# A change to a kernel

A Trainium2 kernel in raw Bass. Each change is traced through the code before it is run; then its result is given, and at the end why.

## The inputs

The reference program's inputs, by name, type and shape:

~~~text
x: float32 [6250, 64]
src: int32 [206250]
dst: int32 [206250]
edge_weight: float32 [206250]
L0_gnn_W1_rel: float32 [64, 64]
L0_gnn_W1_root: float32 [64, 64]
L0_gnn_b1: float32 [64]
L0_gnn_W2_rel: float32 [64, 64]
L0_gnn_W2_root: float32 [64, 64]
L0_gnn_b2: float32 [64]
L1_gnn_Qw0: float32 [64, 64]
L1_gnn_Qb0: float32 [64]
L1_gnn_Ww0: float32 [64, 128]
L1_gnn_Wb0: float32 [64]
L1_gnn_Qw1: float32 [64, 64]
L1_gnn_Qb1: float32 [64]
L1_gnn_Ww1: float32 [64, 128]
L1_gnn_Wb1: float32 [64]
L2_gnn_W1: float32 [64, 64]
L2_gnn_b1: float32 [64]
L2_gnn_W2: float32 [64, 64]
L2_gnn_b2: float32 [64]
L3_gnn_W1: float32 [128, 64]
L3_gnn_b1: float32 [64]
L3_gnn_W2: float32 [64, 64]
L3_gnn_b2: float32 [64]
~~~

## The kernel

This version passes the check below. Parts that the changes do not touch are left out, as marked.

~~~python
import numpy as np
import concourse.bass as bass
from concourse import mybir
from concourse.alu_op_type import AluOpType as ALU
F32, I32, BF16 = mybir.dt.float32, mybir.dt.int32, mybir.dt.bfloat16
ACT = mybir.ActivationFunctionType
AX = mybir.AxisListType
PE_ENGINE, ACT_ENGINE, DVE_ENGINE = (
    mybir.EngineType.PE, mybir.EngineType.Activation, mybir.EngineType.DVE)
P = 128
N_NODES, N_EDGES, D = 6250, 206250, 64
BLOCKS = -(-N_NODES // P)
COLS = -(-N_EDGES // P)
G, SLOTS = 8, 4
ROUND = G * SLOTS
TILES = -(-(COLS + BLOCKS) // ROUND) * ROUND
# ... lines 17 to 21 left out
TCH = TILES // P
BANK = 512
PER_BANK, ACC = 7, 72
NBANK = BLOCKS // PER_BANK
LAST_PLACE = (NBANK - 1) * BANK + (PER_BANK - 1) * ACC
ROW = D + 1
PAD_NODE, PAD_LOW = 8191, 200.0
CH = 4
CHUNKS = 2 * NBANK
# ... lines 31 to 37 left out
CAP = 64
HALVES = P // CAP
WPB = P // HALVES
NWIN = BLOCKS * WPB
WCH = -(-NWIN // P)
PAIRS = WCH * HALVES
CW = BLOCKS + 1
WG, OCT = 4, 16
# ... lines 46 to 53 left out
HOTS, PSETS, FETCHES = 3, 3, 3
WRONGS = WCH * P * P - N_EDGES
X3 = 3 * D
# ... lines 57 to 65 stand in the diff
ROWS = ["c1", "c2", "w0", "w1", "bi1", "bi2", "e1"]
class Steps:
    def __init__(self, engine, sem):
        self.engine, self.sem, self.n = engine, sem, 0
# ... lines 70 to 81 left out
def build(nc, x_in, src_in, dst_in, w_in, edges_in, halves_in, firsts_in, coarse_in, mats_in, rows_in, qb_in, e2b_in, out):
    from contextlib import ExitStack
    ctx = ExitStack()
    with ctx:
        def tensors_of(scope):
            return lambda name, shape, dt=F32: scope.enter_context(nc.sbuf_tensor(name, shape, dt))
        def sem(name):
            return ctx.enter_context(nc.semaphore(name))
        def dram(name, shape, dt=F32):
            return nc.dram_tensor(name, shape, dt, kind="Internal").ap()
        tables = [dram(f"table{k}", [P * BLOCKS, D]) for k in range(2)]
        low_d = dram("low_d", [TILES, P])
        place_d = dram("place_d", [3, TCH, P], I32)
# ... lines 95 to 101 stand in the diff
        row_iota = sb("row_iota", [P, P])
        part_iota = sb("part_iota", [P, 1])
        block_iota = sb("block_iota", [P, BK])
        tile_iota = sb("tile_iota", [P, TCH])
        ident = sb("ident", [P, P])
# ... lines 107 to 111 left out
        bi_stack = sb("bi_stack", [P, D])
        edge_w = sb("edge_w", [D, 2, D])
# ... lines 114 to 119 stand in the diff
        stat = sb("stat", [P, 4, BLOCKS])
        xT = sb("xT", [P, 3, BANK])
        qT = sb("qT", [P, 2, BANK])
        scope = ExitStack()
        with scope:
# ... lines 125 to 133 left out
            before_first = sb("before_first", [P, PAIRS])
            row_of = sb("row_of", [P, PAIRS, 2], I32)
            fetch = sb("fetch", [P, FETCHES, 2, HALVES, 3, CAP], I32)
# ... lines 137 to 142 stand in the diff
            weight_w = sb("weight_w", [P, 2, P])
            left_w = sb("left_w", [P, P])
# ... lines 145 to 147 left out
            w_line = sb("w_line", [P, 2, LINE])
# ... lines 149 to 152 left out
            before = sb("before", [P, P])
# ... lines 154 to 183 left out
        half = wide[:, :].bitcast(BF16)
# ... lines 185 to 199 left out
        with scope:
            sb = tensors_of(scope)
            tab = sb("tab", [P, 2, BLOCKS * X3 // 2])
            sums_d = sb("sums_d", [P, 2 * PER_BANK, ROW])
# ... lines 204 to 223 left out
            ends_t = sb("ends_t", [P, 2, 2, P])
            stream = sb("stream", [P, STREAMS, LINE])
        d_started = pairs_d[:, :, :, :].rearrange("p a b f -> p (a b f)")[:, 0:TCH * (BLOCKS - 1)]\
            .rearrange("p (c b) -> p c b", c=TCH)
        d_bits = rest[:, :, :, :].rearrange("p a b f -> p (a b f)").bitcast(I32).rearrange("p (k e) -> p k e", k=4)
        ends = qT[:, 0, :].rearrange("p (a k e) -> p a k e", a=2, k=2)
# ... lines 230 to 235 stand in the diff
            return acc[:, k * BANK:(k + 1) * BANK]
        def by_node(t):
# ... lines 238 to 253 left out
        line_stored = [sem(f"line_stored{s}") for s in range(2)]
# ... lines 255 to 258 left out
        dense_sums, dense_out = sem("dense_sums"), sem("dense_out")
# ... lines 260 to 267 left out
        dve_step, dve_node_step, pool_step = sem("dve_step"), sem("dve_node_step"), sem("pool_step")
# ... lines 269 to 282 left out
        streamed = [sem(f"streamed{s}") for s in range(STREAMS)]
        deg_read = sem("deg_read")
        at_turned, at_laid = sem("at_turned"), sem("at_laid")
        at_stored = [sem(f"at_stored{s}") for s in range(2)]
        block_summed, block_taken = sem("block_summed"), sem("block_taken")
        counts_made, counts_summed = sem("counts_made"), sem("counts_summed")
        ends_found, ends_made, ends_turned, ends_laid = (
            sem("ends_found"), sem("ends_made"), sem("ends_turned"), sem("ends_laid"))
        ends_fetched = [sem(f"ends_fetched{s}") for s in range(2)]
        low_kept = [sem(f"low_kept{s}") for s in range(2)]
# ... lines 293 to 298 stand in the diff
        STAGE_NO = {CONV1: 0, CONV2: 1, MEAN1: 2, MEAN2: 3, TO_SRC: 4, EDGE: 5}
        ROOT_NO = {CONV2: 0, MEAN1: 4, MEAN2: 7, BY_SRC: 13, EDGE: 20}
        DEGREE_ROOT = 3
        TABLE_OF = {0: 0, 1: 1, 2: 0, 3: 1, 5: 0}
# ... lines 303 to 307 left out
        def sync_build(sp):
# ... lines 309 to 317 left out
            sp.dma_start(e2[D:ROW, :], e2b_in).then_inc(in_weights, 16)
# ... lines 319 to 325 stand in the diff
        def gpsimd_build(pool):
# ... lines 327 to 356 left out
        def vector_build(dve):
# ... lines 358 to 366 left out
            def fine_rows(b0, b1, which):
                of = slice(b0, b1)
                dve.wait_ge(fine_fetched[which], 16 * (b1 - b0))
# ... lines 370 to 376 left out
            def shape(c):
                one, two = fetch[:, c % FETCHES, 0], fetch[:, c % FETCHES, 1]
                to = shape_w[:, c % 2]
                of = node_no[:, c * HALVES:(c + 1) * HALVES].unsqueeze(2).to_broadcast([P, HALVES, CAP])
                dve.wait_ge(fetched[c % FETCHES], 32 * HALVES * (c // FETCHES + 1))
                step(v.tensor_tensor(mask[:, :, :], one[:, :, 1, :], of, ALU.is_equal))
                for k in range(2):
                    v.copy_predicated(two[:, :, k, :], mask[:, :, :], one[:, :, k, :])
                step(v.copy_predicated(two[:, :, 2, :], mask[:, :, :], one[:, :, 2, :]))
# ... lines 386 to 391 stand in the diff
                v.tensor_copy(to[:, 1], bits[:, 1])
                v.scalar_tensor_tensor(to[:, 0], wrong[:, :, :], PAD_LOW, bits[:, 0], ALU.mult, ALU.max)\
# ... lines 394 to 431 left out
            v.tensor_copy(iota_c[:, :], row_iota[:, 0:CW])
# ... lines 433 to 438 stand in the diff
            v.tensor_tensor(edge_w[:, 0, :], mat("e1a"), mat("e1b"), ALU.subtract)
# ... lines 440 to 457 left out
        def scalar_build(act):
            def lay(c):
# ... lines 460 to 464 left out
                nc.scalar.copy(weight_w[:, c % 2, :], of[:, 2, :]).then_inc(chunk_laid, 1)
            lay(0)
            for g in range(GROUPS_W):
                b, i = divmod(g, PER_BLOCK)
                if i == 0 and b >= 2:
                    act.wait_ge(line_stored[b % 2], 32 * (b // 2))
# ... lines 471 to 474 left out
                for m, line in enumerate((a_line, w_line)):
                    to = line[:, b % 2, :].rearrange("p (k h n) -> p h n k", n=WPB, h=HALVES)
                    ins = nc.scalar.copy(to[:, :, i * WG:(i + 1) * WG, :], of[:, :, :, m, 0:BLOCKS])
                ins.then_inc(group_laid, 1)
# ... lines 479 to 481 left out
        def tensor_build(pe):
            mm = nc.tensor.matmul
            def turn(c):
# ... lines 485 to 488 left out
                for h in range(HALVES):
                    rows_of, nodes = slice(h * CAP, (h + 1) * CAP), slice(h * WPB, (h + 1) * WPB)
                    for k in range(3):
                        for j in range(HALVES):
                            at = k * P + j * WPB
                            last = mm(bank(6 + c % 2)[rows_of, at:at + WPB], of[k][:, j, :], ident[:, nodes],
                                      start=True, stop=True)
                last.then_inc(chunk_turned, 1)
            pe.wait_ge(consts, 1)
            turn(0)
            for g in range(GROUPS_W):
# ... lines 500 to 516 left out
                last.then_inc(group_built, 1)
            pe.wait_ge(wrongs_summed, 1)
            mm(bank(6)[:, 0:1], ones[:, :], wrong_sum[:, 0:1], start=True, stop=True).then_inc(wrongs_total, 1)
# ... lines 520 to 530 left out
        def layer_norm(dve, node, n, part, h, own=False):
# ... lines 532 to 575 left out
        def tensor_turn(pe, layer, c, source):
# ... lines 577 to 583 left out
            last.then_inc(turned, 1)
        def tensor_q(pe, layer, c):
# ... lines 586 to 590 left out
            nc.tensor.matmul(bank(2 + q % 2)[0:D, 0:cols], mat("q0" if layer == 2 else "q1"),
                             xT[0:D, n % 3, 0:cols], start=True, stop=True).then_inc(q_sums, 1)
        def tensor_dense(pe, layer, c):
# ... lines 594 to 599 left out
            if n >= 2:
                pe.wait_ge(dense_out, n - 1)
# ... lines 602 to 618 left out
            last.then_inc(dense_sums, 1)
        def scalar_turn(act, layer, c):
# ... lines 621 to 626 left out
            nc.scalar.copy(xT[0:width, n % 3, 0:cols], bank(n % 2)[0:width, 0:cols]).then_inc(turned_out, 1)
# ... lines 628 to 635 left out
        def vector_q(dve, layer, c):
# ... lines 637 to 639 left out
            nc.vector.scalar_tensor_tensor(qT[0:D, q % 2, 0:cols], qT[0:D, q % 2, 0:cols], SLOPE,
                                           qT[0:D, q % 2, 0:cols], ALU.mult, ALU.max).then_inc(q_ready, 1)
# ... lines 642 to 884 left out
            def part_roots(edge_pass, j):
                if edge_pass == MEAN2:
                    roots(ROOT_NO[MEAN2] + 2 * j, PARTS[j])
                    roots(ROOT_NO[MEAN2] + 2 * j + 1, PARTS[j])
                elif edge_pass != CONV1:
                    roots(ROOT_NO[edge_pass] + j, PARTS[j])
# ... lines 891 to 1188 left out
        def tensor_general(pe):
# ... lines 1190 to 1197 left out
            def dense(layer, source, c0, c1):
# ... lines 1199 to 1213 left out
                pe.wait_ge(dense_out, layer * CHUNKS + c1)
# ... lines 1215 to 1223 left out
            pe.wait_ge(low_copied, TCH)
# ... lines 1225 to 1236 left out
            def convolve(edge_pass, layer):
# ... lines 1238 to 1242 left out
                columns = ROW if edge_pass in (MEAN1, MEAN2) else D
                with pe.Fori(0, ROUNDS) as i:
                    for s in range(SLOTS):
                        at = i * ROUND + s * G
                        to = blocks_of(2 if edge_pass == BY_SRC else 0, at)
# ... lines 1248 to 1250 left out
                        for t in range(G):
# ... lines 1252 to 1254 left out
                            last = mm(acc[:, bass.ds(to[t], columns)], hot[:, s, t, :],
                                      ring[:, s, t, 0:columns],
                                      start=False, stop=True, skip_group_check=True)
                        last.then_inc(group_used, 1)
# ... lines 1259 to 1273 left out
            with pe.Fori(0, ROUNDS) as i:
                for s in range(SLOTS):
# ... lines 1276 to 1278 left out
                    for t in range(G):
                        last = mm(bank(s)[:, t * D:(t + 1) * D], hotT[:, s, t * P:(t + 1) * P],
                                  y[:, bass.ds(of[t], D)], start=True, stop=True)
                    last.then_inc(group_used, 1)
            pe.wait_ge(idx_staged, (STAGE_NO[TO_SRC] + 1) * GROUPS)
            pe.wait_ge(map_loaded, 48)
            convolve(BY_SRC, 5)
# ... lines 1286 to 1301 stand in the diff
            return min(QUAD, BLOCKS - g * QUAD)
        def sync_dense(sp):
            def load(n):
                p, b = divmod(n, BLOCKS)
                if n >= STREAMS:
                    m = n - STREAMS
                    sp.wait_ge(block_summed, m + 1)
                    if m < BLOCKS:
                        sp.wait_ge(at_laid, QUADS * (m + 1))
                        sp.wait_ge(deg_read, m + 1)
                to = counts_of(n % STREAMS) if p < 2 else stream[:, n % STREAMS, :]
                sp.dma_start(to, (a_d if p < 2 else w_d)[b]).then_inc(streamed[n % STREAMS], 16)
            def store_turned(b):
                sp.wait_ge(at_laid, QUADS * (b + 1))
                line, whole = at_line[b % 2], (QUADS - 1) * QUAD * P
                sp.dma_start(at_d[0:QUADS - 1, :, b, :].rearrange("g p s -> p g s"),
                             line[:, 0:whole].rearrange("p (g s) -> p g s", g=QUADS - 1))\
                    .then_inc(at_stored[b % 2], 16)
# ... lines 1320 to 1347 stand in the diff
                    sp.wait_ge(piece_used, i - PIECE_SLOTS + 1)
                cols = quad_blocks(g) * P
                with nc.allow_non_contiguous_dma(reason="the last block's rows"):
                    sp.dma_start(pieces[:, i % PIECE_SLOTS, :].rearrange("p (d s) -> p d s", d=PIECE)[:, :, 0:cols],
                                 at_d[g, :, j * PIECE:(j + 1) * PIECE, 0:cols]).then_inc(piece_in[i % PIECE_SLOTS], 16)
            for j in range(2):
                sp.wait_ge(low_kept[j], 16 * -(-(TCH - j) // 2))
                sp.wait_ge(ends_stored[j], 16 * -(-(TCH - j) // 2))
            sp.wait_ge(map_stored, 32)
            sp.wait_ge(dense_out, CHUNKS * LAYERS)
            sp.dma_start(tables[0].rearrange("(p b) f -> p (b f)", p=P), y64(5)).then_inc(table_stored, 16)
            sp.wait_ge(table_stored, 16)
            sp.dma_start(weight[:, :], ends_d[0]).then_inc(ends_loaded, 16)
            sp.dma_start(low[:, :], ends_d[1]).then_inc(ends_loaded, 16)
# ... lines 1362 to 1366 left out
        def gpsimd_dense(pool):
            pool.wait_ge(ends_found, 1)
            for c in range(TCH):
                if c >= 2:
                    pool.wait_ge(ends_made, c - 1)
# ... lines 1372 to 1378 left out
        def scalar_dense(act):
            def roots(n, part=(0, NBANK)):
                cols = slice(part[0] * PER_BANK, part[1] * PER_BANK)
                act.wait_ge(root_in, n + 1)
                nc.scalar.activation(stat[:, 3, cols], stat[:, 2, cols], ACT.Sqrt).then_inc(root_out, 1)
            def part_roots(p, k):
                if p == MEAN2:
                    roots(ROOT_OF[p] + 2 * k, (k, k + 1))
                    roots(ROOT_OF[p] + 2 * k + 1, (k, k + 1))
                elif p != CONV1:
                    roots(ROOT_OF[p] + k, (k, k + 1))
            def part_turn(p, k):
                for c in (2 * k, 2 * k + 1):
                    scalar_turn(act, LAYER[p], c)
                if p in (CONV2, MEAN1):
                    for c in (2 * k, 2 * k + 1):
                        scalar_q(act, LAYER[p], c)
            def lay_turned(b):
                if b >= 2:
                    act.wait_ge(at_stored[b % 2], 32 * (b // 2))
                for t in range(QUADS):
                    m = b * QUADS + t
                    cols = quad_blocks(t) * P
# ... lines 1402 to 1410 stand in the diff
                    if b % PER_BANK == 0 and b > 0:
                        part_roots(p, b // PER_BANK - 1)
                    if b % PER_BANK == 1 and b > 1:
# ... lines 1414 to 1429 stand in the diff
            act.wait_ge(edge_ready, 1)
# ... lines 1431 to 1433 left out
        def vector_dense(dve):
            v = nc.vector
            node = Steps(dve, dve_node_step)
            def table_chunk(layer, c):
                b0, nb = chunk_blocks(c)
                dve.wait_ge(dense_sums, layer * CHUNKS + c + 1)
                both = bank(4 + (layer * CHUNKS + c) % 2)[:, 0:nb * P].rearrange("p (b w) -> p b w", b=nb)
                left, right = both[:, :, 0:D], both[:, :, D:]
                rv = r[:, b0 * D:(b0 + nb) * D].rearrange("p (b f) -> p b f", b=nb)
                if layer in (0, 1, 4):
                    high, mid, lowest = (x3(layer)[:, b0:b0 + nb, k * D:(k + 1) * D] for k in range(3))
                    of, left_over = rest[:, 0, 0:nb, :], rest[:, 1, 0:nb, :]
                    if layer == 4:
                        node(v.tensor_tensor(
                            of, left, dinv[:, b0:b0 + nb].unsqueeze(2).to_broadcast([P, nb, D]), ALU.mult))
                    else:
                        of = left
                    node(v.tensor_copy(high, of))
# ... lines 1452 to 1461 stand in the diff
                else:
                    name = {0: "c1", 1: "c2", 2: "w0", 3: "w1", 5: "e1"}[layer]
                    v.tensor_tensor(rv, right, bias(name, nb), ALU.add).then_inc(dense_out, 1)
            def part_table(p, k):
                for c in (2 * k, 2 * k + 1):
                    table_chunk(LAYER[p], c)
            def part_q(p, k):
                if p in (CONV2, MEAN1):
# ... lines 1470 to 1476 stand in the diff
                wide_s1 = s1.unsqueeze(2).to_broadcast([P, PER_BANK, D])
                node(v.tensor_scalar(s0, wsum, 0.0, None, ALU.is_equal))
                node(v.tensor_tensor(s0, s0, wsum, ALU.add))
# ... lines 1480 to 1490 left out
            def part_norms(p, k):
                part = (k, k + 1)
                sums_of = sums_d[:, k % 2 * PER_BANK:(k % 2 + 1) * PER_BANK, :]
                hf = h_d[:, k % 2, :]
                hv = hf.rearrange("p (j f) -> p j f", f=D)
                rf = flat(part, r[:, :])
                if p in (CONV1, CONV2):
                    node(v.tensor_tensor(hv, sums_of[:, :, 0:D], rf.rearrange("p (j f) -> p j f", f=D), ALU.add))
                    node(v.tensor_scalar(hf, hf, 0.0, None, ALU.max))
                elif p == MEAN1:
                    mean_norm(ROOT_OF[p] + k, part, sums_of, hf)
                elif p == MEAN2:
                    mean_norm(ROOT_OF[p] + 2 * k, part, sums_of, hf)
                else:
                    by = dinv[:, k * PER_BANK:(k + 1) * PER_BANK].unsqueeze(2).to_broadcast([P, PER_BANK, D])
                    node(v.tensor_tensor(hv, sums_of[:, :, 0:D], by, ALU.mult))
                    node(v.tensor_tensor(hf, hf, rf, ALU.add))
                if p in (CONV2, BY_SRC):
                    layer_norm(dve, node, ROOT_OF[p] + k, part, hf, own=True)
                elif p == MEAN2:
                    layer_norm(dve, node, ROOT_OF[p] + 2 * k + 1, part, hf, own=True)
                    xb = flat(part, x[:, :]).rearrange("p (b f) -> p b f", f=D)
# ... lines 1513 to 1526 stand in the diff
                    dve.wait_ge(deg_read, n)
                node(v.tensor_reduce(deg_b[:, :], counts_of(n % STREAMS).rearrange("p (b d) -> p b d", d=P),
                                     AX.X, ALU.add))
                v.tensor_tensor(deg[:, :], deg[:, :], deg_b[:, :], ALU.add).then_inc(deg_read, 1)
            def edge_tiles():
                starts, grows = d_shift[:, 0, :], d_shift[:, 1, :]
                begun = d_started
                block_tiles(node, d_totals, d_total, d_total_i, d_first_tile)
                tile_blocks(node, d_first_tile, begun, d_map_f)
                node(v.tensor_scalar(d_map_i[:, 1, :], d_map_f[:, :], float(D), None, ALU.mult))
                tile_places(node, d_map_f, d_total_i, d_total, d_map_i[:, 0, :]).then_inc(map_made, 1)
                node(v.tensor_tensor_scan(starts, d_totals[:, :], d_totals[:, :], 0.0, ALU.add, ALU.max))
                node(v.tensor_tensor(starts, starts, d_totals[:, :], ALU.subtract))
                node(v.scalar_tensor_tensor(starts, d_first_tile[:, :], -float(P), starts, ALU.mult, ALU.add))
                node(v.tensor_tensor(grows[:, 1:BLOCKS], starts[:, 1:BLOCKS], starts[:, 0:BLOCKS - 1],
                                     ALU.subtract))
                node(v.tensor_tensor(begun, begun,
                                     d_shift[:, 1:2, 1:BLOCKS].to_broadcast([P, TCH, BLOCKS - 1]), ALU.mult))
                node(v.tensor_reduce(edge0[:, :], begun, AX.X, ALU.add))
                node(v.scalar_tensor_tensor(edge0[:, :], tile_iota[:, :], float(P), edge0[:, :],
                                            ALU.mult, ALU.add))
                node(v.tensor_copy(edge0_i[:, :], edge0[:, :]))
                node(v.tensor_scalar(d_row_of[:, :, 0], edge0_i[:, :], 7, None, ALU.arith_shift_right))
                node(v.tensor_copy(edge0[:, :], d_row_of[:, :, 0]))
                node(v.tensor_scalar(edge0_i[:, :], edge0_i[:, :], P - 1, None, ALU.bitwise_and))
                node(v.tensor_copy(offset[:, :], edge0_i[:, :]))
                v.tensor_scalar(d_row_of[:, :, 1], edge0[:, :], 1.0, None, ALU.add).then_inc(ends_found, 1)
            def tile_ends(c):
                one, two = d_fetch[:, c % 2, 0], d_fetch[:, c % 2, 1]
                dve.wait_ge(ends_fetched[c % 2], 32 * (c // 2 + 1))
                node(v.tensor_scalar(d_mask[:, :], row_iota[:, :], offset[:, c:c + 1], None, ALU.is_ge))
                v.copy_predicated(two[:, 0, :], d_mask[:, :], one[:, 0, :])
                node(v.copy_predicated(two[:, 1, :], d_mask[:, :], one[:, 1, :]))
                s_low, s_blk, d_blk, d_low = (d_bits[:, k, :] for k in range(4))
                v.tensor_scalar(s_low, two[:, 0, :], P - 1, None, ALU.bitwise_and)
                v.tensor_scalar(s_blk, two[:, 0, :], 7, None, ALU.arith_shift_right)
                v.tensor_scalar(d_blk, two[:, 1, :], 7, None, ALU.arith_shift_right)
                node(v.tensor_scalar(d_low, two[:, 1, :], P - 1, None, ALU.bitwise_and))
                if c >= 2:
                    dve.wait_ge(ends_turned, c - 1)
                    dve.wait_ge(low_kept[c % 2], 16 * (c // 2))
                v.tensor_scalar(d_wrong[:, :], d_blk, d_map_f[:, c:c + 1], None, ALU.not_equal)
                node(v.scalar_tensor_tensor(ends[:, c % 2, 0, :], s_low, float(BLOCKS), s_blk, ALU.mult, ALU.add))
                v.tensor_scalar(ends[:, c % 2, 0, :], ends[:, c % 2, 0, :], float(P * BLOCKS - 1), None, ALU.min)
                v.scalar_tensor_tensor(ends[:, c % 2, 1, :], d_wrong[:, :], PAD_LOW, d_low, ALU.mult, ALU.max)\
                    .then_inc(ends_made, 1)
# ... lines 1573 to 1576 left out
            for c in range(CHUNKS):
                table_chunk(0, c)
# ... lines 1579 to 1609 stand in the diff
                for t in range(quad_blocks(g)):
                    of = bank((6, 2)[g % 2] + t // 2)[:, t % 2 * X3:(t % 2 + 1) * X3]
                    ins = v.tensor_reduce(sums_d[:, (g * QUAD + t) % (2 * PER_BANK), 0:D],
                                          of.rearrange("p (k f) -> p f k", k=3), AX.X, ALU.add)
                ins.then_inc(quad_taken, 1)
# ... lines 1615 to 1629 left out
        def tensor_dense_path(pe):
            mm = nc.tensor.matmul
# ... lines 1632 to 1639 left out
            def part_turn(p, k):
                pe.wait_ge(nodes_ready, NBANK * (LAYER[p] - 1) + k + 1)
                for c in (2 * k, 2 * k + 1):
                    tensor_turn(pe, LAYER[p], c, nodes_of(LAYER[p], c))
            def part_q(p, k):
                if p in (CONV2, MEAN1):
                    for c in (2 * k, 2 * k + 1):
                        tensor_q(pe, LAYER[p], c)
            def part_dense(p, k):
                for c in (2 * k, 2 * k + 1):
                    tensor_dense(pe, LAYER[p], c)
# ... lines 1651 to 1653 left out
            mm(bank(2)[:, 0:PAIRS], ones[:, :], d_counts[:, :], start=True, stop=True).then_inc(counts_summed, 1)
            for c in range(CHUNKS + 1):
                if c < CHUNKS:
                    tensor_turn(pe, 0, c, nodes_of(0, c))
# ... lines 1658 to 1676 stand in the diff
                        if b % PER_BANK == 1 and b > 1 and s == 20:
                            part_turn(p, b // PER_BANK - 1)
                        if b % PER_BANK == 1 and b > 1 and s == 34:
# ... lines 1680 to 1694 stand in the diff
                            if m >= 2:
                                pe.wait_ge(at_laid, m - 1)
                            for u in range(quad_blocks(t)):
                                s = t * QUAD + u
                                turn = mm(bank(2 + m % 2)[:, u * P:(u + 1) * P], line[:, s * P:(s + 1) * P],
                                          ident_b[:, :], start=True, stop=True)
                            turn.then_inc(at_turned, 1)
# ... lines 1702 to 1707 stand in the diff
                if g >= 2:
                    pe.wait_ge(quad_taken, g - 1)
                for j in range(PIECES):
                    i = g * PIECES + j
                    pe.wait_ge(piece_in[i % PIECE_SLOTS], 16 * (i // PIECE_SLOTS + 1))
                    for d in range(PIECE):
                        for t in range(quad_blocks(g)):
                            at = d * QUAD * P + t * P
                            first, last_one = j == 0 and d == 0, j == PIECES - 1 and d == PIECE - 1
                            last = mm(bank((6, 2)[g % 2] + t // 2)[:, t % 2 * X3:(t % 2 + 1) * X3],
                                      pieces[:, i % PIECE_SLOTS, at:at + P], x3(4)[:, j * PIECE + d, :],
                                      start=first and t % 2 == 0, stop=last_one, skip_group_check=True)
                    last.then_inc(piece_used, 1)
# ... lines 1721 to 1727 left out
            pe.wait_ge(dense_out, CHUNKS * LAYERS)
# ... lines 1729 to 1813 left out
~~~

## The check

Each version is built for the chip and then run in the instruction-level simulator with its race detector on. The run must end, and the outputs must be finite and agree with the reference within bounds. A version can fail by a data race, a semaphore race, a deadlock, NaN or inf, wrong values, a read of memory that it has not written, or a refusal by the build. The simulator fills memory that was never written with NaN and refuses most reads of bytes that still belong to an earlier tile.

## Change 1, to the kernel above

~~~diff
--- before.py
+++ after.py
@@ -57,9 +57,10 @@
 LINE = BLOCKS * P
 QUAD = 4
 QUADS = -(-BLOCKS // QUAD)
+assert TCH == QUADS
 PIECE = 7
 PIECES = BLOCKS // PIECE
-STREAMS, PIECE_SLOTS = 4, 14
+STREAMS, PIECE_SLOTS, W_SLOTS = 4, 14, 7
 assert NWIN % OCT == 0 and WPB % WG == 0 and CW % 2 == 0 and WG * 2 * CW <= BANK and HALVES == 2
 MATS = ["c1_rel", "c1_root", "c2_rel", "c2_root", "q0", "wa0", "wb0", "q1", "wa1", "wb1",
         "bi1", "bi2", "e1a", "e1b", "e2"]
@@ -95,7 +96,7 @@
         slots_d = dram("slots_d", [P * TILES, 3])
         rows_d = dram("rows_d", [P * TILES, ROW])
         a_d = dram("a_d", [BLOCKS, P, LINE], BF16)
-        w_d = dram("w_d", [BLOCKS, P, LINE])
+        w_d = dram("w_d", [QUADS, P, BLOCKS, QUAD * P])
         at_d = dram("at_d", [QUADS, P, BLOCKS, QUAD * P], BF16)
         ends_d = dram("ends_d", [2, P, TILES])
         sb = tensors_of(ctx)
@@ -114,6 +115,8 @@
         e2 = sb("e2", [ROW, D])
         flags = sb("flags", [P, 2], I32)
         wrongs = sb("wrongs", [P, PAIRS])
+        wsums = sb("wsums", [P, PAIRS])
+        ident2 = sb("ident2", [P, D])
         x = sb("x", [P, BLOCKS * D])
         r = sb("r", [P, BLOCKS * D])
         dinv = sb("dinv", [P, BLOCKS])
@@ -137,6 +140,7 @@
             mask = sb("mask", [P, HALVES, CAP], I32)
             bits = sb("bits", [P, 2, HALVES, CAP], I32)
             wrong = sb("wrong", [P, HALVES, CAP])
+            own_w = sb("own_w", [P, HALVES, CAP])
             shape_w = sb("shape_w", [P, 2, 2, HALVES, CAP])
             nums = sb("nums", [P, 2, 2, P, 2], BF16)
             parts_w = sb("parts_w", [P, 2, P, 3, 2], BF16)
@@ -230,6 +234,8 @@
         at_line = [stream[:, j, LINE // 2:].bitcast(BF16) for j in range(2)]
         pieces = stream[:, :, :].rearrange("p a n -> p (a n)").bitcast(BF16)\
             .rearrange("p (a n) -> p a n", a=PIECE_SLOTS)
+        sums_t = tab[:, 1, BLOCKS * D:BLOCKS * D + 2 * QUAD * P].rearrange("p (a n) -> p a n", a=2)
+        w_pieces = stream[:, :, :].rearrange("p a n -> p (a n)").rearrange("p (a n) -> p a n", a=W_SLOTS)
         acc = ctx.enter_context(nc.psum_tensor("acc", [P, 8 * BANK], F32))
         spare = acc[:, NBANK * BANK:]
         def bank(k):
@@ -293,6 +299,9 @@
         ends_stored = [sem(f"ends_stored{s}") for s in range(2)]
         piece_in = [sem(f"piece_in{s}") for s in range(PIECE_SLOTS)]
         piece_used, quad_taken = sem("piece_used"), sem("quad_taken")
+        w_here = [sem(f"w_here{s}") for s in range(W_SLOTS)]
+        w_used, sums_laid, sums_turned, sums_taken = (
+            sem("w_used"), sem("sums_laid"), sem("sums_turned"), sem("sums_taken"))
         ends_loaded, edge_ready, counts_read = sem("ends_loaded"), sem("edge_ready"), sem("counts_read")
         CONV1, CONV2, MEAN1, MEAN2, TO_SRC, BY_SRC, EDGE = range(7)
         GATHER_NO = {CONV1: 0, CONV2: 1, MEAN1: 2, MEAN2: 3, EDGE: 4}
@@ -319,7 +328,9 @@
             for b in range(BLOCKS):
                 sp.wait_ge(group_laid, PER_BLOCK * (b + 1))
                 sp.dma_start(a_d[b], a_line[:, b % 2, :]).then_inc(line_stored[b % 2], 16)
-                sp.dma_start(w_d[b], w_line[:, b % 2, :]).then_inc(line_stored[b % 2], 16)
+                g, t = divmod(b, QUAD)
+                sp.dma_start(w_d[g, :, :, t * P:(t + 1) * P], w_line[:, b % 2, :].rearrange("p (k n) -> p k n", n=P))\
+                    .then_inc(line_stored[b % 2], 16)
             for j in range(2):
                 sp.wait_ge(line_stored[j], 32 * -(-(BLOCKS - j) // 2))
             sp.sem_inc(build_over, 1)
@@ -386,6 +397,9 @@
                 v.tensor_scalar(bits[:, 0], two[:, :, 0, :], P - 1, None, ALU.bitwise_and)
                 v.tensor_scalar(bits[:, 1], two[:, :, 0, :], 7, None, ALU.arith_shift_right)
                 step(v.tensor_tensor(wrong[:, :, :], two[:, :, 1, :], of, ALU.not_equal))
+                step(v.scalar_tensor_tensor(own_w[:, :, :], wrong[:, :, :], 0.0, two[:, :, 2, :].bitcast(F32),
+                                            ALU.is_equal, ALU.mult))
+                v.tensor_reduce(wsums[:, c * HALVES:(c + 1) * HALVES], own_w[:, :, :], AX.X, ALU.add)
                 if c >= 2:
                     dve.wait_ge(chunk_turned, c - 1)
                 v.tensor_reduce(wrongs[:, c * HALVES:(c + 1) * HALVES], wrong[:, :, :], AX.X, ALU.add)
@@ -433,6 +447,7 @@
             v.memset(ones[:, :], 1.0)
             v.tensor_scalar(ident[:, :], row_iota[:, :], part_iota[:, :], None, ALU.is_equal)
             step(v.tensor_scalar(ident_b[:, :], row_iota[:, :], part_iota[:, :], None, ALU.is_equal))
+            step(v.tensor_tensor(ident2[:, :], ident[:, 0:D], ident[:, D:], ALU.add))
             v.engine_nop().then_inc(consts, 1)
             fine_rows(0, SOON, 0)
             dve.wait_ge(in_weights, 16 * 7)
@@ -1286,16 +1301,13 @@
             tensor_edge(pe, EDGE * GROUPS, GATHER_NO[EDGE] * ROUNDS)
         ROOT_OF = {CONV2: 1, MEAN1: 8, MEAN2: 15, BY_SRC: 29, EDGE: 36}
         LAYER = {CONV1: 1, CONV2: 2, MEAN1: 3, MEAN2: 4, BY_SRC: 5}
-        PASS_NO = {CONV1: 0, CONV2: 1, MEAN1: 2, MEAN2: 3}
+        PASS_NO = {CONV1: 0, CONV2: 1}
         QUAD_OF = [-(-PER_BANK * (k + 1) // QUAD) - 1 for k in range(NBANK)]
         PART_OF = {g: k for k, g in enumerate(QUAD_OF)}
-        ENDS_AT = 3
         def counts_of(slot):
             return stream[:, slot, 0:LINE // 2].bitcast(BF16)
         def x3(layer):
             return tab[:, layer % 2, :].bitcast(BF16).rearrange("p (b f) -> p b f", f=X3)
-        def y65(layer):
-            return tab[:, layer % 2, 0:BLOCKS * ROW].rearrange("p (b f) -> p b f", f=ROW)
         def y64(layer):
             return tab[:, layer % 2, 0:BLOCKS * D]
         def quad_blocks(g):
@@ -1320,28 +1332,39 @@
                 with nc.allow_non_contiguous_dma(reason="the last block's rows"):
                     sp.dma_start(at_d[QUADS - 1, :, b, 0:LINE - whole], line[:, whole:LINE])\
                         .then_inc(at_stored[b % 2], 16)
-            for n in range(4 * BLOCKS):
-                p, b = divmod(n, BLOCKS)
-                if n == 2 * BLOCKS:
-                    for j in range(2):
-                        sp.wait_ge(at_stored[j], 32 * -(-(BLOCKS - j) // 2))
+            for n in range(2 * BLOCKS):
                 load(n)
                 if STREAMS <= n < STREAMS + BLOCKS:
                     store_turned(n - STREAMS)
-                if p == 2 and b == 10:
+            for j in range(2):
+                sp.wait_ge(at_stored[j], 32 * -(-(BLOCKS - j) // 2))
+            sp.wait_ge(block_summed, 2 * BLOCKS)
+            def store_ends(c):
+                sp.wait_ge(ends_made, c + 1)
+                sp.dma_start(low_d[c * P:(c + 1) * P, :], ends[:, c % 2, 1, :]).then_inc(low_kept[c % 2], 16)
+                sp.wait_ge(ends_laid, c + 1)
+                sp.dma_start(ends_d[:, :, c * P:(c + 1) * P].rearrange("k p t -> p k t"),
+                             ends_t[:, c % 2, :, :]).then_inc(ends_stored[c % 2], 16)
+            for n in range(2 * QUADS):
+                g = n % QUADS
+                cols = quad_blocks(g) * P
+                for j in range(PIECES):
+                    i = n * PIECES + j
+                    if i >= W_SLOTS:
+                        sp.wait_ge(w_used, i - W_SLOTS + 1)
+                    sp.dma_start(w_pieces[:, i % W_SLOTS, :].rearrange("p (d s) -> p d s", d=PIECE)[:, :, 0:cols],
+                                 w_d[g, :, j * PIECE:(j + 1) * PIECE, 0:cols]).then_inc(w_here[i % W_SLOTS], 16)
+                if n == 3:
                     sp.wait_ge(map_made, 1)
                     with nc.allow_non_contiguous_dma(reason="a small table"):
                         for m in range(2):
                             sp.dma_start(place_d[m].rearrange("c p -> p c"), d_map_i[:, m, :])\
                                 .then_inc(map_stored, 16)
-                if p == 3 and b % ENDS_AT == 1 and 7 <= b < 7 + ENDS_AT * TCH:
-                    c = (b - 7) // ENDS_AT
-                    sp.wait_ge(ends_made, c + 1)
-                    sp.dma_start(low_d[c * P:(c + 1) * P, :], ends[:, c % 2, 1, :]).then_inc(low_kept[c % 2], 16)
-                    sp.wait_ge(ends_laid, c + 1)
-                    sp.dma_start(ends_d[:, :, c * P:(c + 1) * P].rearrange("k p t -> p k t"),
-                                 ends_t[:, c % 2, :, :]).then_inc(ends_stored[c % 2], 16)
-            sp.wait_ge(block_summed, 4 * BLOCKS)
+                if n >= QUADS + 2:
+                    store_ends(g - 2)
+            store_ends(TCH - 2)
+            store_ends(TCH - 1)
+            sp.wait_ge(w_used, 2 * QUADS * PIECES)
             for i in range(QUADS * PIECES):
                 g, j = divmod(i, PIECES)
                 if i >= PIECE_SLOTS:
@@ -1402,9 +1425,15 @@
                     act.wait_ge(at_turned, m + 1)
                     nc.scalar.copy(at_line[b % 2][:, t * QUAD * P:t * QUAD * P + cols],
                                    bank(2 + m % 2)[:, 0:cols]).then_inc(at_laid, 1)
+            def lay_ends(c):
+                act.wait_ge(ends_turned, c + 1)
+                if c >= 2:
+                    act.wait_ge(ends_stored[c % 2], 16 * (c // 2))
+                nc.scalar.copy(ends_t[:, c % 2, :, :],
+                               bank(2 + c % 2)[:, 0:2 * P].rearrange("p (k t) -> p k t", k=2)).then_inc(ends_laid, 1)
             for c in range(CHUNKS):
                 scalar_turn(act, 0, c)
-            for p in (CONV1, CONV2, MEAN1, MEAN2):
+            for p in (CONV1, CONV2):
                 if p == CONV2:
                     roots(0)
                 for b in range(BLOCKS):
@@ -1414,16 +1443,25 @@
                         part_turn(p, b // PER_BANK - 1)
                     if p == CONV1:
                         lay_turned(b)
-                    if p == MEAN2 and b % ENDS_AT == 2 and b < ENDS_AT * TCH:
-                        c = b // ENDS_AT
-                        act.wait_ge(ends_turned, c + 1)
-                        if c >= 2:
-                            act.wait_ge(ends_stored[c % 2], 16 * (c // 2))
-                        nc.scalar.copy(ends_t[:, c % 2, :, :],
-                                       bank(2 + c % 2)[:, 0:2 * P].rearrange("p (k t) -> p k t", k=2))\
-                            .then_inc(ends_laid, 1)
                 part_roots(p, NBANK - 1)
                 part_turn(p, NBANK - 1)
+            for p in (MEAN1, MEAN2):
+                for g in range(QUADS):
+                    n = (p - MEAN1) * QUADS + g
+                    if g - 1 in PART_OF:
+                        part_turn(p, PART_OF[g - 1])
+                    if p == MEAN2 and g >= 1:
+                        lay_ends(g - 1)
+                    act.wait_ge(w_used, PIECES * (n + 1))
+                    if n >= 2:
+                        act.wait_ge(sums_turned, n - 1)
+                    cols = quad_blocks(g) * P
+                    nc.scalar.copy(sums_t[:, n % 2, 0:cols], bank(6 + n % 2)[:, 0:cols]).then_inc(sums_laid, 1)
+                    if g in PART_OF:
+                        part_roots(p, PART_OF[g])
+                part_turn(p, NBANK - 1)
+                if p == MEAN2:
+                    lay_ends(TCH - 1)
             for k in range(NBANK):
                 part_roots(BY_SRC, k)
                 part_turn(BY_SRC, k)
@@ -1452,10 +1490,8 @@
                     node(v.tensor_tensor(left_over, of, high, ALU.subtract))
                     node(v.tensor_copy(mid, left_over))
                     node(v.tensor_tensor(lowest, left_over, mid, ALU.subtract))
-                elif layer == 5:
-                    v.tensor_copy(y64(5)[:, b0 * D:(b0 + nb) * D].rearrange("p (b f) -> p b f", f=D), left)
                 else:
-                    v.tensor_copy(y65(layer)[:, b0:b0 + nb, 0:D], left)
+                    v.tensor_copy(y64(layer)[:, b0 * D:(b0 + nb) * D].rearrange("p (b f) -> p b f", f=D), left)
                 if layer == 4:
                     node(v.tensor_tensor(rv, right, bias("bi1", nb), ALU.add))
                     v.tensor_tensor(rv, rv, bias("bi2", nb), ALU.add).then_inc(dense_out, 1)
@@ -1470,7 +1506,7 @@
                     for c in (2 * k, 2 * k + 1):
                         vector_q(dve, LAYER[p], c)
             def mean_norm(n, part, sums_of, hf):
-                wsum = sums_of[:, :, D]
+                wsum = wsums[:, part[0] * PER_BANK:part[1] * PER_BANK]
                 s0, s1, s2, s3 = (stat[:, k, part[0] * PER_BANK:part[1] * PER_BANK] for k in range(4))
                 hv = hf.rearrange("p (j f) -> p j f", f=D)
                 rf = flat(part, r[:, :])
@@ -1513,14 +1549,17 @@
                     v.tensor_copy(pairs_d[:, k % 2, :, 0:D], xb)
                     node(v.tensor_tensor(pairs_d[:, k % 2, :, D:], xb, xb, ALU.mult))
                 v.engine_nop().then_inc(nodes_ready, 1)
-            def take(p, n, b):
+            def take(n, b):
                 dve.wait_ge(block_summed, n + 1)
-                to = sums_d[:, b % (2 * PER_BANK), :]
-                if p in (CONV1, CONV2):
-                    v.tensor_reduce(to[:, 0:D], bank(6 + n % 2)[:, 0:X3].rearrange("p (k f) -> p f k", k=3),
-                                    AX.X, ALU.add).then_inc(block_taken, 1)
-                else:
-                    v.tensor_copy(to, bank(6 + n % 2)[:, 0:ROW]).then_inc(block_taken, 1)
+                v.tensor_reduce(sums_d[:, b % (2 * PER_BANK), 0:D],
+                                bank(6 + n % 2)[:, 0:X3].rearrange("p (k f) -> p f k", k=3),
+                                AX.X, ALU.add).then_inc(block_taken, 1)
+            def take_turned(n, g):
+                dve.wait_ge(sums_turned, n + 1)
+                for t in range(quad_blocks(g)):
+                    ins = v.tensor_copy(sums_d[:, (g * QUAD + t) % (2 * PER_BANK), 0:D],
+                                        bank(6 + n % 2)[:, t * D:(t + 1) * D])
+                ins.then_inc(sums_taken, 1)
             def count_degrees(n):
                 dve.wait_ge(streamed[n % STREAMS], 16 * (n // STREAMS + 1))
                 if n >= 1:
@@ -1579,31 +1618,37 @@
             dve.wait_ge(counts_summed, 1)
             node(v.tensor_copy(d_totals[:, 0:PAIRS], bank(2)[:, 0:PAIRS]))
             v.engine_nop().then_inc(counts_read, 1)
-            for p in (CONV1, CONV2, MEAN1, MEAN2):
+            for p in (CONV1, CONV2):
                 dve.wait_ge(dense_out, CHUNKS * LAYER[p])
                 if p == CONV2:
                     dve.wait_ge(deg_read, BLOCKS)
                     degree_roots(dve, node, deg, 0)
-                if p in (CONV2, MEAN1):
-                    node(v.memset(y65(LAYER[p])[:, :, D:ROW], 1.0))
                 for b in range(BLOCKS):
                     n = PASS_NO[p] * BLOCKS + b
                     if p == CONV1:
                         count_degrees(n)
-                    take(p, n, b)
-                    if b % PER_BANK == 0 and b > 0:
+                    take(n, b)
+                    if b % PER_BANK == 1 and b > 1:
                         part_q(p, b // PER_BANK - 1)
-                    if b % PER_BANK == 1 and b > 1:
+                    if b % PER_BANK == 2 and b > 2:
                         part_table(p, b // PER_BANK - 1)
                     if b % PER_BANK == PER_BANK - 1:
-                        dve.wait_ge(block_taken, n + 1)
                         part_norms(p, b // PER_BANK)
-                    if p == MEAN1 and b == 3:
-                        edge_tiles()
-                    if p == MEAN2 and b % ENDS_AT == 1 and b < ENDS_AT * TCH:
-                        tile_ends(b // ENDS_AT)
                 part_q(p, NBANK - 1)
                 part_table(p, NBANK - 1)
+            for p in (MEAN1, MEAN2):
+                dve.wait_ge(dense_out, CHUNKS * LAYER[p])
+                for g in range(QUADS):
+                    take_turned((p - MEAN1) * QUADS + g, g)
+                    if g in PART_OF:
+                        dve.wait_ge(sums_taken, (p - MEAN1) * QUADS + g + 1)
+                        part_norms(p, PART_OF[g])
+                        part_q(p, PART_OF[g])
+                        part_table(p, PART_OF[g])
+                    if p == MEAN1 and g == 1:
+                        edge_tiles()
+                    if p == MEAN2:
+                        tile_ends(g)
             dve.wait_ge(dense_out, CHUNKS * LAYER[BY_SRC])
             for g in range(QUADS):
                 dve.wait_ge(piece_used, PIECES * (g + 1))
@@ -1658,19 +1703,31 @@
                 if c >= 1:
                     tensor_dense(pe, 0, c - 1)
             pe.wait_ge(counts_read, 1)
-            for p in (CONV1, CONV2, MEAN1, MEAN2):
-                conv = p in (CONV1, CONV2)
-                table = x3(LAYER[p] - 1) if conv else y65(LAYER[p] - 1)
-                columns = X3 if conv else ROW
+            def turn_ends(c):
+                pe.wait_ge(ends_made, c + 1)
+                if c >= 2:
+                    pe.wait_ge(ends_laid, c - 1)
+                for k in range(2):
+                    turn = mm(bank(2 + c % 2)[:, k * P:(k + 1) * P], ends[:, c % 2, k, :], ident[:, :],
+                              start=True, stop=True)
+                turn.then_inc(ends_turned, 1)
+            def turn_sums(n):
+                pe.wait_ge(sums_laid, n + 1)
+                for t in range(quad_blocks(n % QUADS)):
+                    last = mm(bank(6 + n % 2)[:, t * D:(t + 1) * D], sums_t[:, n % 2, t * P:(t + 1) * P], ident2[:, :],
+                              start=True, stop=True)
+                last.then_inc(sums_turned, 1)
+            for p in (CONV1, CONV2):
+                table = x3(LAYER[p] - 1)
                 pe.wait_ge(dense_out, CHUNKS * LAYER[p])
                 for b in range(BLOCKS):
                     n = PASS_NO[p] * BLOCKS + b
-                    line = counts_of(n % STREAMS) if conv else stream[:, n % STREAMS, :]
+                    line = counts_of(n % STREAMS)
                     pe.wait_ge(streamed[n % STREAMS], 16 * (n // STREAMS + 1))
                     if n >= 2:
                         pe.wait_ge(block_taken, n - 1)
                     for s in range(BLOCKS):
-                        last = mm(bank(6 + n % 2)[:, 0:columns], line[:, s * P:(s + 1) * P], table[:, s, :],
+                        last = mm(bank(6 + n % 2)[:, 0:X3], line[:, s * P:(s + 1) * P], table[:, s, :],
                                   start=s == 0, stop=s == BLOCKS - 1)
                         if s == BLOCKS - 1:
                             last.then_inc(block_summed, 1)
@@ -1680,15 +1737,6 @@
                             part_q(p, b // PER_BANK - 1)
                         if b % PER_BANK == 2 and b > 2 and s == 20:
                             part_dense(p, b // PER_BANK - 1)
-                        if p == MEAN2 and b % ENDS_AT == 2 and b < ENDS_AT * TCH and s == 40:
-                            c = b // ENDS_AT
-                            pe.wait_ge(ends_made, c + 1)
-                            if c >= 2:
-                                pe.wait_ge(ends_laid, c - 1)
-                            for k in range(2):
-                                turn = mm(bank(2 + c % 2)[:, k * P:(k + 1) * P], ends[:, c % 2, k, :], ident[:, :],
-                                          start=True, stop=True)
-                            turn.then_inc(ends_turned, 1)
                     if p == CONV1:
                         for t in range(QUADS):
                             m = b * QUADS + t
@@ -1702,6 +1750,42 @@
                 part_turn(p, NBANK - 1)
                 part_q(p, NBANK - 1)
                 part_dense(p, NBANK - 1)
+            pe.wait_ge(block_taken, 2 * BLOCKS)
+            for p in (MEAN1, MEAN2):
+                table = y64(LAYER[p] - 1)
+                pe.wait_ge(dense_out, CHUNKS * LAYER[p])
+                for g in range(QUADS):
+                    n = (p - MEAN1) * QUADS + g
+                    cols = quad_blocks(g) * P
+                    if n >= 2:
+                        pe.wait_ge(sums_taken, n - 1)
+                    for j in range(PIECES):
+                        i = n * PIECES + j
+                        pe.wait_ge(w_here[i % W_SLOTS], 16 * (i // W_SLOTS + 1))
+                        for d in range(PIECE):
+                            s = j * PIECE + d
+                            half = slice(s % 2 * D, (s % 2 + 1) * D)
+                            last = mm(bank(6 + n % 2)[half, 0:cols], table[:, s * D:(s + 1) * D],
+                                      w_pieces[:, i % W_SLOTS, d * QUAD * P:d * QUAD * P + cols],
+                                      start=s < 2, stop=s >= BLOCKS - 2)
+                        last.then_inc(w_used, 1)
+                        k = PART_OF.get(g - 1)
+                        if j == 0 and g >= 1:
+                            turn_sums(n - 1)
+                        if k is not None and j == 3:
+                            part_turn(p, k)
+                        if k is not None and j == 4:
+                            part_q(p, k)
+                        if k is not None and j == 5:
+                            part_dense(p, k)
+                        if p == MEAN2 and g >= 1 and j == PIECES - 1:
+                            turn_ends(g - 1)
+                turn_sums((p - MEAN1) * QUADS + QUADS - 1)
+                part_turn(p, NBANK - 1)
+                part_q(p, NBANK - 1)
+                part_dense(p, NBANK - 1)
+                if p == MEAN2:
+                    turn_ends(TCH - 1)
             pe.wait_ge(dense_out, CHUNKS * LAYER[BY_SRC])
             pe.wait_ge(ends_laid, TCH)
             for g in range(QUADS):
~~~

### Trace

1. Hunks in order.
   - Constants: `assert TCH == QUADS`, `W_SLOTS` = 7.
   - `w_d` reshaped to [QUADS, P, BLOCKS, 512].
   - New `wsums`, `ident2`, `own_w`; views `sums_t` (in `tab[:, 1]`) and `w_pieces` (all of `stream`).
   - Semaphores `w_here` ×7, `w_used`, `sums_laid`, `sums_turned`, `sums_taken`.
   - Build store of `w_d`; `own_w`/`wsums` in `shape`; `ident2` before `consts`.
   - `PASS_NO`, `ENDS_AT` and `y65` cut.
   - Sync: 98 count loads, then 2*13*7 weight pieces, `store_ends`.
   - Scalar: `lay_ends`, and copies of banks 6/7 to `sums_t`.
   - Vector: `y64` for layers 2 and 3, `wsum` from `wsums`, `take` and `take_turned`, convolution loop reordered with one wait removed, new mean loop.
   - Tensor: `turn_ends`, `turn_sums`, mean passes with table as stationary operand.

2. Sizes. BLOCKS = 49, COLS = 1612, TILES = 52*32 = 1664, TCH = 13, QUADS = 13, so the assert holds. `stream` has 4*6272 = 25088 floats, and 25088/7 = 3584 = 7*512, one piece. `sums_t` spans 3136 to 4160 of 4704. The new SBUF is 200 + 256 + 512 bytes per partition; the total cannot be formed from the printed lines.

3. `w_d` layout. Block b is stored at `w_d[g, :, :, t*P:(t+1)*P]` as [128, 49, 128], in runs of 512 bytes. The load takes `w_d[g, :, j*7:(j+1)*7, 0:cols]`. For g = 12, cols = 128, the columns that block 48 wrote. Every byte read has a writer, and `line_stored` is waited for at 32 per block. The existing `ends_d` store has 512-byte runs with no permission block, so the run length is not new.

4. `wsums`. `wrong` is stepped, `own_w` is stepped, then it is reduced. Wrong entries give 0*w, and the same weights already pass through the turning matmul, where a NaN would have spread. PAIRS = 50, and c = 0..24 writes all of it; column 2c+j is block 2c+j. `mean_norm` reads columns 7k to 7k+6, at most 48. The old ones column is thus replaced by the same sum.

5. Mean matmul. The output is `bank(6 + n % 2)[half, 0:cols]`, partitions 0-63 for even s and 64-127 for odd s. `start=s < 2` begins each half once; s = 47 and s = 48 end them. Do two open groups in one bank clear each other? The Trainium skill's PSUM page puts the zero region at bank × written quadrants, so the halves are independent. `ident2` has ones at p = j and p = 64 + j, so `turn_sums` adds both halves and restores [node, feature].

6. Bank reuse in the mean passes. For n = 0: `w_used` reaches 7, scalar copies bank 6 and raises `sums_laid`; at j = 0 of n = 1 the tensor engine turns into bank 6 while n = 1 accumulates in bank 7. At n = 2 `pe.wait_ge(sums_taken, n - 1)` asks for 1. At n = 25 it asks for 24. Slot reuse of `sums_t` is covered by `act.wait_ge(sums_turned, n - 1)`.

7. Stream takeover. Before the first weight load, sync waits for both `at_stored` counts and `block_summed` 98; the loads already waited for `deg_read` 49 and `at_laid` 637. All readers of `stream` are covered. `sums_t` overlaps `x3(1)`, last read in CONV2; the first write follows `w_used` 7, issued after those matmuls, and matmuls complete in order. `y64(3)` ends at 3136, so it does not touch `sums_t`.

8. Mean parts. QUAD_OF = 1, 3, 5, 6, 8, 10, 12. At g = 3, blocks 14 and 15 land in slots 0 and 1, whose part 0 was used at g = 1. At g = 12, block 48 lands in slot 6 of part 6. `dve.wait_ge(sums_taken, ...+ g + 1)` stands between the copies and `part_norms`.

9. Ends. Could `store_ends` stall the loads for ever? At n = 15 sync needs `ends_made` 1 and `ends_laid` 1; tile 0 is made at g = 0 of MEAN2 and turned at j = 6 of n = 14, whose pieces are loaded. At n = 3 `map_made` needs `edge_tiles` at g = 1, after part 0's dense at n = 2, j = 5, also loaded. No cycle appears here.

10. Convolution loop on the vector engine. The removed line is `dve.wait_ge(block_taken, n + 1)` ahead of `part_norms(p, b // PER_BANK)`. Take CONV1, b = 6, n = 6: `count_degrees(6)`, then `take(6, 6)` waits for `block_summed` 7 and issues `v.tensor_reduce(sums_d[:, 6, 0:D], ...)` with `.then_inc(block_taken, 1)`. b % 7 is 6, so neither `part_q` nor `part_table` runs. `part_norms(CONV1, 0)` follows at once.

11. Does anything inside `part_norms` wait for that reduce? Its head only forms views. Its first instruction is `node(v.tensor_tensor(hv, sums_of[:, :, 0:D], ...))`, with `sums_of` = slots 0 to 6, so it reads slot 6. The body of `Steps` is left out; `node` here wraps the reader, while the reduce is a bare instruction signalling only `block_taken`. That semaphore is now waited for by the tensor engine alone (`n - 1`, and 98 at the end).

12. Is queue order enough? The Trainium skill's VectorE page says the DRAIN does not make a same-engine read-after-write safe, and that a writer's tail was seen stale without a semaphore. The kernel elsewhere puts a `node` or a wait between such pairs, and the new mean loop waits for `sums_taken`. So slot 6 is written and read unordered. It recurs at every seventh block of CONV1 and CONV2, with slot 6 or 13.

13. Moved calls: `part_q` at b % 7 == 1 and `part_table` at 2 follow the tensor engine's work at those same blocks, so they add no cycle.

14. Ranking. The missing wait is met at block 6 of CONV1, before any mean code runs, on every schedule. No certain build refusal or deadlock was found. The forecast is a data race on `sums_d` between the reduce in `take` and the first add in `part_norms`.

Verdict before the run: it fails with a data race (chance of passing: 5 in 100).

### Result

The version failed with a data race.

~~~text
RaceCondition: Single-core race (core 0)
READ(sums_d) without proper synchronization with prior op WRITE(sums_d) which is DVE instruction #1138, but this READ is only synchronized with DVE instructions through #1136.
Prior Instruction I-14548 : DVE TensorReduce wait:S[block_summed]>=7 out=[dt.float32@sums_d_set+390:[[910, 128], [1, 64]]] in=[dt.float32@acc_set+3072:[[4096, 128], [1, 64], [64, 3]]] op=AluOpType.add axis=AxisListType.X  update:S[block_taken]++1
Current Instruction I-14549 : DVE TensorTensor out=[dt.float32@h_d_set:[[896, 128], [1, 448]]] in=[dt.float32@sums_d_set:[[910, 128], [65, 7], [1, 64]], dt.float32@r_set:[[3136, 128], [1, 448]]] op=AluOpType.add  update:S[dve_node_step]++1
~~~

## Trying a fix

Steps 10 to 12 found it. The READ, I-14549, is the first add of `part_norms(CONV1, 0)`; the WRITE, #1138, is I-14548, the reduce of `take(6, 6)` that waits for `block_summed` 7. Its offset 390 is 6*65, slot 6, while synchronization reaches only #1136. The deleted `block_taken` wait must return.

~~~diff
--- before.py
+++ after.py
@@ -1634,4 +1634,5 @@
                         part_table(p, b // PER_BANK - 1)
                     if b % PER_BANK == PER_BANK - 1:
+                        dve.wait_ge(block_taken, n + 1)
                         part_norms(p, b // PER_BANK)
                 part_q(p, NBANK - 1)
~~~

Each `take` adds one to `block_taken`, so n + 1 covers the reduce of block n and all earlier ones, in both convolutions. The vector engine issued that reduce itself, so the wait closes no cycle. The mean loop already waits for `sums_taken`. The remaining risk is a fault hidden behind this one: the mean passes and the order of the end stores have not been proved by this run. Chance of passing: 84 in 100.

The patched version passed the check.

The patched version passed, so the wait removes the race and no second fault shows in the simulator; it was not run on a chip. The patch cures the fault with the one line that the change had deleted. It gives up only the unguarded start of `part_norms`; the weight pieces, the turned sums, `ident2`, `wsums` and the moved `part_q` and `part_table` all stay. A wait after every reduce in `take` would order more pairs than the fault needs.

## Why change 1 failed

The deciding rule is that queue order on DVE does not make a read-after-write safe. It comes from the message and from the Trainium skill's VectorE page. Before the change, `dve.wait_ge(block_taken, n + 1)` ahead of `part_norms` protected the last block's reduce.

On a chip, that page measured stale reads between two consecutive DVE ops without a semaphore. Here slot 6 holds the last 64 of the 7*64 = 448 elements of `sums_d` per partition that the add reads; whether they would come back stale was not run.

The trace in hindsight. Steps 10 and 11 decided it, and they hold: `take` signals only `block_taken`, and no vector-engine wait followed. Step 12 gave the rule. Its list of slots is right but short. In CONV2 `count_degrees` does not run between two takes, and the wait for `block_summed` only implies `block_taken` n - 1. By the printed lines the reduce of the block before (slot 5 or 12) then had no wait either; the restored wait covers it too.

Recounted and right: `QUAD_OF` 1, 3, 5, 6, 8, 10, 12; 25088/7 = 3584; `at_laid` 13*49 = 637; `sums_t` 3136 to 4160 of 4704.

Step 11's view of `Steps`, with its body left out, is borne out by the message for this pair. Step 4's remark on the weights in the turning matmul leans on left-out lines. The patched version's pass settles, for the simulator, the doubts on the half-bank groups, bank reuse, stream takeover and `store_ends`.

To carry over. When a wait on VectorE disappears, find every instruction that it covered, not just those whose increments it counted, and, for read-after-write, check that each later reader of their outputs still has some wait or explicit drain covering it. Program order on that engine does not supply one.
